# A change to a kernel

A Trainium2 kernel in raw Bass. Each change is traced through the code before it is run; then its result is given, and at the end why.

## The inputs

From the reference program:

~~~python
kernel_name = 'mk_xattn_ffn_d1_seqx_r8_ee8f6a'
~~~

The reference program's inputs, by name, type and shape:

~~~text
x: float32 [4, 256, 128]
ctx_1024: float32 [4, 256, 128]
L0_xattn_Wq: float32 [128, 128]
L0_xattn_bq: float32 [128]
L0_xattn_Wk: float32 [128, 128]
L0_xattn_bk: float32 [128]
L0_xattn_Wv: float32 [128, 128]
L0_xattn_bv: float32 [128]
L0_xattn_Er: float32 [256, 8]
L0_ffn_gate: float32 [128, 8]
L0_ffn_W1: float32 [8, 128, 256]
L0_ffn_b1: float32 [8, 256]
L0_ffn_W2: float32 [8, 256, 128]
L0_ffn_b2: float32 [8, 128]
~~~

## The kernel

This version passes the check below. Parts that the changes do not touch are left out, as marked.

~~~python
from contextlib import ExitStack
import numpy as np
from concourse import bass, mybir
F32 = mybir.dt.float32
I32 = mybir.dt.int32
U32 = mybir.dt.uint32
BF16 = mybir.dt.bfloat16
ALU = mybir.AluOpType
ACT = mybir.ActivationFunctionType
AX = mybir.AxisListType
B, S, D, H, DH = 4, 256, 128, 16, 8
E, HID = 8, 256
P = 128
TILES = B * S // P
ROWS = 8
GROUPS = 4
BLOCK = ROWS * GROUPS
BLOCKS = B * S // BLOCK
PER_BATCH = S // BLOCK
# ... lines 20 to 49 left out
    after = np.where(np.arange(BLOCK)[None, None, :] > row, MASKED, 0.0).astype(np.float32)
# ... lines 51 to 62 left out
WINDOWS = window(PER_BATCH, 0)
def er_windows(er):
# ... lines 65 to 67 left out
    for k in range(PER_BATCH):
# ... lines 69 to 72 left out
ORDER = [(b, k) for b in range(B) for k in range(PER_BATCH)]
# ... lines 74 to 76 left out
JOBS = [[2 * b, 2 * b + 1] for b in range(B)]
# ... lines 78 to 84 left out
STAGES = ([[n] for n in range(PER_BATCH - 2)]
          + [[n, n + 1] for n in range(PER_BATCH - 2, BLOCKS, 2)])
TURN_AT = [[]] + STAGES[:-1]
LAST_TURNS = STAGES[-1]
IN_PARTS = [k >= PARTS_FROM for _, k in ORDER]
def parts_count(n):
    return sum(IN_PARTS[:n + 1])
UNITS_BEFORE = [0]
for _n in range(BLOCKS):
    UNITS_BEFORE.append(UNITS_BEFORE[-1] + len(units_of(_n)))
def by_act(n, c):
    b, k = ORDER[n]
    return c == 1 or b < B - 1 and k in (6, 7) or b and k == 1 or b == B - 1 and k in (0, 2, 3, 5)
BY_ACT = [by_act(_n, c) for _n in range(BLOCKS) for c, _, _ in units_of(_n)]
def copies_count(unit, by_act):
    return sum(who == by_act for who in BY_ACT[:unit + 1])
KV, LN_T, Q, Q_T, ROWS_0, ROWS_1, ROWS_2, ROWS_3, K_LN_T, V_Q = range(10)
FIRST_STEPS = (LN_T, Q, Q_T, KV, ROWS_0, ROWS_1, ROWS_2, ROWS_3)
STEPS = (K_LN_T, V_Q, Q_T, ROWS_0, ROWS_1, ROWS_2, ROWS_3)
ROWS_STEPS = (ROWS_0, ROWS_1, ROWS_2, ROWS_3)
LATE_VARIANCES = 6
DIAGONAL_AT = STEPS.index(Q_T)
POOL_HEADS = 6
VALUES_T, LN2_T, GATE, COUNT = range(4)
VW = 32
WARM = (6, 2, 0, 2, 2, 0, 4, 4)
ER_CHUNKS = tuple((k, k + 1) for k in range(PER_BATCH))
# ... lines 112 to 118 stand in the diff
for _b in range(1, B):
    VALUES_AT[PER_BATCH * _b + 3] = 2 * _b - 1
    if _b > 1:
        VALUES_AT[PER_BATCH * _b + 1] = 2 * _b - 2
TILE_AT = [[] for n in range(BLOCKS)]
for _j in range(B - 1):
    TILE_AT[PER_BATCH * (_j + 1)].append((_j, VALUES_T, 2 * _j))
    TILE_AT[PER_BATCH * (_j + 1) + 3].append((_j, VALUES_T, 2 * _j + 1))
    TILE_AT[PER_BATCH * (_j + 1) + (5 if _j < ROUTED else 6)].append((_j, LN2_T, None))
# ... lines 128 to 134 stand in the diff
    return len(FIRST_STEPS) + len(STEPS) * (b - 1) + STEPS.index(step) + 1
def copied_count(b, step):
    return done_count(b, step) - len(ROWS_STEPS) * b
def tile_count(j, step, u=None):
    return tiles_before(j) + 2 * j + (JOBS[j].index(u) + 1 if step == VALUES_T else len(JOBS[j]) + step)
def tiles_before(j):
    return 2 * j + min(j, ROUTED)
def gates_count(j):
    return 1 + max(0, j - ROUTED + 1)
def build(nc, t):
    ctx = ExitStack()
    with ctx:
        def sb(name, shape, dt=F32):
            return ctx.enter_context(nc.sbuf_tensor(name, shape, dt))
        def ps(name, shape, dt=F32):
            return ctx.enter_context(nc.psum_tensor(name, shape, dt))
        def sem(name):
            return ctx.enter_context(nc.semaphore(name))
        x_sb = sb("x_sb", [P, TILES, D])
        ctxT = sb("ctxT", [D, B * S])
        wqkv = sb("wqkv", [D, 3 * D + 1])
        wqT, wkT, wvT = (wqkv[:, i * D:(i + 1) * D] for i in range(3))
        bk_col = wqkv[:, 3 * D:3 * D + 1]
        bias_all = sb("bias_all", [P, 2, D])
        bq_all, bv_all = bias_all[:, 0, :], bias_all[:, 1, :]
        bq_scaled = sb("bq_scaled", [P, D])
        windows = sb("windows", [P, 2, WINDOWS])
        mask_sb = sb("mask_sb", [ROWS, HP + MASK_W])
        mask_bf = sb("mask_bf", [P, HP + MASK_W], BF16)
        wide = sb("wide", [P, P + ROWS + H])
        ident = wide[:, 0:P]
        row_mask = wide[:, P:P + ROWS]
        head_mask = wide[:, P + ROWS:P + ROWS + H]
        route = sb("route", [P, ROUTE_W])
        tri, ones = route[:, TRI:TRI + P], route[:, ONES:ONES + P]
        base_row, lane_row = route[:, BASE:BASE + E], route[:, LANE:LANE + E]
        full_tiles = route[:, FULL:UPTO].rearrange("p (e m) -> p e m", e=E)
        upto = route[:, UPTO:SLOT].rearrange("p (e f) -> p e f", e=E)
# ... lines 173 to 179 stand in the diff
        var_eps = sb("var_eps", [P, TILES])
        rstd = sb("rstd", [P, TILES])
        minus_half = sb("minus_half", [P, TILES])
        centre = sb("centre", [D, D])
        wqc = sb("wqc", [D, D])
        xT = sb("xT", [D, S])
        kT = sb("kT", [D, B, S])
        v_one = sb("v_one", [P, TILES, H, VW])
        q_sb = sb("q_sb", [P, 2, D])
        qT = sb("qT", [D, 2, P])
        q_expand = sb("q_expand", [P, 2, HALF, 2, ROWS * DH])
        q_mix = sb("q_mix", [P, 2, 2, 2, P // ROWS, HALF, ROWS])
        neg_max = sb("neg_max", [P, 4, GROUPS])
        probs = sb("probs", [P, 4, GROUPS * S])
        probsT = sb("probsT", [P, 3, H, P])
        inv_sum = sb("inv_sum", [P, H])
        pv_sb = sb("pv_sb", [P, 2, H // 4, P])
        attn = sb("attn", [P, H, DH])
        x1 = sb("x1", [P, TILES, D])
        stats2 = sb("stats2", [P, 2, 6])
        mean_var2 = sb("mean_var2", [P, 2, 2])
        var_eps2 = sb("var_eps2", [P, 2])
        rstd2 = sb("rstd2", [P, 2])
        xn2 = sb("xn2", [P, TILES, D])
        xn2T = sb("xn2T", [D, 2, 2, P])
# ... lines 205 to 208 left out
        gate_sum = sb("gate_sum", [P, TILES])
        top_index = sb("top_index", [P, 2, E], U32)
        top_lane = sb("top_lane", [P, 2, TOP])
        chosen = sb("chosen", [P, TILES, TOP, E])
        member = sb("member", [P, TILES, E])
        prior = sb("prior", [P, 2 * ROUTED + 1, E])
        place = sb("place", [P, 2, E])
        placed = sb("placed", [P, 2, TOP, E])
        slot = sb("slot", [P, 2 * ROUTED, TOP])
        slot_at = sb("slot_at", [P, 2 * ROUTED, TOP], U32)
        weighed = sb("weighed", [P, 2 * ROUTED, TOP, E])
        top_gate = sb("top_gate", [P, 2 * ROUTED, TOP])
        over = sb("over", [P, E, TOKENS // P])
        tiles_of = sb("tiles_of", [P, E])
        summed = sb("summed", [P, E, E])
        ends = sb("ends", [P, E])
        jump = sb("jump", [P, E])
        ended = sb("ended", [P, SLOT_TILES, E])
        lane_of = sb("lane_of", [P, SLOT_TILES])
        lane_at = sb("lane_at", [P, SLOT_TILES], I32)
        jumped = sb("jumped", [P, SLOT_TILES, E])
        row_of = sb("row_of", [P, SLOT_TILES])
        row_at = sb("row_at", [P, SLOT_TILES], U32)
        first = sb("first", [P, E])
        shift = sb("shift", [P, E])
# ... lines 234 to 240 stand in the diff
        inv_gate_sum = sb("inv_gate_sum", [P, TILES])
        denom = sb("denom", [P, TILES])
        guarded = sb("guarded", [P, TILES])
        inv_denom = sb("inv_denom", [P, TILES])
        gates = sb("gates", [P, TILES, E])
        zeros = sb("zeros", [P, P + 512], BF16)
        hT = sb("hT", [P, HT_BUFS, 2, S])
        sc = [ps(f"sc{i}", [P, GROUPS, S]) for i in range(2)]
        pt = [ps(f"pt{i}", [P, GROUPS * P]) for i in range(2)]
        tile_ps = ps("tile_ps", [P, 512])
        prep_ps = ps("prep_ps", [P, 512])
        h_ps = [sc[0][:, 2 * i:2 * i + 2, :] for i in range(2)]
        o_ps = [sc[1][:, 2 * i, :].rearrange("p (s d) -> p s d", d=D) for i in range(2)]
        slot_o_ps = [bank[:, 0:2 * D].rearrange("p (s d) -> p s d", d=D) for bank in pt]
        def slot_x_ps(p):
            return sc[1][:, 0, :] if p % 2 and p > 1 else prep_ps[:, (p == 1) * 2 * P:(p == 1) * 2 * P + 2 * P]
        def gate_bank(j):
            return sc[1][:, 2:4, :] if j < ROUTED else prep_ps[:, :].rearrange("p (g n) -> p g n", g=2)
        mix_home = q_mix[:, 0].rearrange("p a s g h r -> p (a s g h r)")
        expand_home = q_expand[:, :].rearrange("p s h a c -> p (s h a c)")
        key_home = kT[:, 0:B - 1, :].rearrange("p b n -> p (b n)")
        IN_MIX, IN_EXPAND, PER_HALF = 7, 3, 3
        def weights(i):
            if i < IN_MIX:
                return mix_home[:, PACK * i:PACK * (i + 1)]
# ... lines 266 to 270 left out
        def slots_home(i, w):
            home, at = (ctxT, i) if i < 8 else (key_home, i - 8) if i < 14 else (xT, i - 14)
            return home[:, D * at:D * (at + w)]
        def slot_rows(i):
            return slots_home(i, 1)
        def store_operands(p):
            w = len(pair_tiles(p))
            return (t["ys"][2 * P * p:2 * P * p + P * w, :].rearrange("(s p) d -> p s d", p=P),
                    slots_home(2 * p, w).rearrange("p (s d) -> p s d", d=D))
# ... lines 280 to 313 left out
            q = qT[rows, s, ROWS * g0:ROWS * g1].rearrange("p (g r) -> p g r", r=ROWS)
            mask = head_mask[rows, HALF * half:HALF * (half + 1)]
            return (q_mix[rows, b % 2, half, s, g0:g1, :, :], q.unsqueeze(2).to_broadcast(shape),
                    mask.unsqueeze(1).unsqueeze(3).to_broadcast(shape))
        def head_operands(b, h):
            rows = slice(DH * h, DH * (h + 1))
            return (q_mix[rows, b % 2, h // HALF, :, :, h % HALF, :].rearrange("p s g r -> p (s g) r"),
                    qT[rows, :, :].rearrange("p s (g r) -> p (s g) r", r=ROWS))
        def rows_operands(b, i, half):
            rows = slice(HP * (1 - half), HP * (2 - half))
            src = prep_bank(b, ROWS_0 + i)[rows, :].rearrange("p (h g r) -> p g h r", h=4, r=ROWS)
            h0 = 4 * (i % 2)
            return q_mix[rows, b % 2, half, i // 2, :, h0:h0 + 4, :], src
        def spread_operands(b, k, half):
            keys = BLOCK * (k + 1)
            rows = slice(HP * half, HP * (half + 1))
            out = windows[rows, half, window(k, 0):window(k + 1, 0)].rearrange("p (g n) -> p g n", g=GROUPS)
            return out, kT[rows, b, 0:keys].unsqueeze(1).to_broadcast([HP, GROUPS, keys])
        x_loaded = sem("x_loaded")
        rest_loaded = sem("rest_loaded")
        const_loaded = sem("const_loaded")
        er_loaded = {k0: sem(f"er_loaded_{k0}") for k0, _ in ER_CHUNKS}
        mask_loaded = sem("mask_loaded")
        wqkv_loaded = sem("wqkv_loaded")
        ctx_loaded = sem("ctx_loaded")
        bias_loaded = sem("bias_loaded")
# ... lines 340 to 345 stand in the diff
        rows_scattered = sem("rows_scattered")
        slots_loaded = [sem(f"slots_loaded_{p}") for p in range(PAIRS)]
        slots_stored = sem("slots_stored")
        result_loaded = [sem(f"result_loaded_{u}") for u in range(2 * ROUTED)]
        stored = sem("stored")
        zeroed = sem("zeroed")
        filled = sem("filled")
        bq_ready = sem("bq_ready")
        var_ready = sem("var_ready")
        rstd_ready = sem("rstd_ready")
        centre_ready = sem("centre_ready")
        wq_done = sem("wq_done")
        wq_centred = sem("wq_centred")
        k0_done = sem("k0_done")
        probs_zeroed = sem("probs_zeroed")
        prep_done = sem("prep_done")
        prep_copied = sem("prep_copied")
        rows_copied = sem("rows_copied")
        expanded0 = sem("expanded0")
        expanded = sem("expanded")
        mask_zeroed = sem("mask_zeroed")
        mask_ready = sem("mask_ready")
        first_spread = sem("first_spread")
        spread = [sem(f"spread_{k}") for k in range(PER_BATCH)]
        k0_copied = sem("k0_copied")
# ... lines 371 to 389 left out
        tile_done = sem("tile_done")
        tile_copied = sem("tile_copied")
# ... lines 392 to 418 left out
        def _(sp):
            x_in = t["x"].rearrange("b (s p) d -> p (b s) d", p=P)
            out = t["out"].rearrange("b (s p) d -> p (b s) d", p=P)
            sp.dma_start(x_sb[:, 0:2, :], x_in[:, 0:2, :]).then_inc(x_loaded, 16)
            sp.dma_start(wqkv[:, :], t["wqkv"]).then_inc(wqkv_loaded, 16)
            def er_load(k0, k1):
                c0, c1 = window(k0, 0), window(k1, 0)
                sp.dma_start(windows[HP:P, 0, c0:c1], t["er"][:, c0:c1]).then_inc(er_loaded[k0], 16)
                sp.dma_start(windows[0:HP, 1, c0:c1], t["er"][:, c0:c1]).then_inc(er_loaded[k0], 16)
            def spread_keys(b, k):
                for half in range(2):
                    sp.dma_start(*spread_operands(b, k, half)).then_inc(spread[k], 16)
            def diagonal(b):
                sp.wait_ge(prep_copied, copied_count(b, Q_T))
                for h in range(POOL_HEADS, H):
                    sp.dma_start(*head_operands(b, h)).then_inc(diagonal_loaded, 16)
            def store(b):
                sp.dma_start(out[:, 2 * b:2 * b + 2, :], x1[:, 2 * b:2 * b + 2, :]).then_inc(stored, 16)
            for k0, k1 in ER_CHUNKS[:ER_FIRST]:
                er_load(k0, k1)
            sp.dma_start(x_sb[:, 2:TILES, :], x_in[:, 2:TILES, :]).then_inc(rest_loaded, 16)
            sp.wait_ge(k0_copied, 1)
            for k in range(1, PER_BATCH):
                if k >= ER_FIRST:
                    er_load(*ER_CHUNKS[k])
                spread_keys(0, k)
            for n in range(BLOCKS - PER_BATCH):
                b, k = ORDER[n + PER_BATCH]
                sp.wait_ge(scores_done, n + 1)
                if n % PER_BATCH == 0:
                    sp.wait_ge(prep_copied, copied_count(b, K_LN_T))
                spread_keys(b, k)
                if b > 1 and k == DIAGONAL_AT:
                    diagonal(b)
                if n == 1:
# ... lines 454 to 461 stand in the diff
                                 nothing).then_inc(slots_cleared, 16)
            sp.wait_ge(lane_ready, 1)
            sp.wait_ge(prep_done, done_count(B - 1, ROWS_3))
            sp.wait_ge(scores_done, (B - 1) * PER_BATCH)
            sp.wait_ge(rows_scattered, 16 * 2 * TOP * ROUTED)
            for i in range(SLOT_TILES):
                if i == IN_MIX + IN_EXPAND:
                    sp.wait_ge(scores_done, BLOCKS - 3)
                lane = sp.value_load(lane_at[0:1, i:i + 1], min_val=0, max_val=E - 1)
                sp.dma_start(weights(i), t["packed"][bass.ds(lane, 1), :, :].rearrange("e p f -> (e p) f")
                             ).then_inc(weights_loaded[i // 2], 16)
            for part in range(PACKED_PARTS):
                e0, e1 = E // PACKED_PARTS * part, E // PACKED_PARTS * (part + 1)
                sp.dma_start(packed[:, e0:e1, :], t["packed"][e0:e1].rearrange("e p f -> p e f")
                             ).then_inc(packed_loaded[part], 16)
            for p in range(PAIRS):
                sp.wait_ge(slot_out_copied, p + 1)
                sp.dma_start(*store_operands(p)).then_inc(slots_stored, 16)
            sp.wait_ge(added, E)
            store(ROUTED)
            for b in range(ROUTED):
                sp.wait_ge(combined, 2 * b + 2)
                store(b)
            sp.wait_ge(added, 2 * E)
            store(B - 1)
            sp.wait_ge(stored, 16 * B)
        @block.gpsimd
        def _(pool):
# ... lines 490 to 524 left out
            expand(1)
            heads(0, 1)
            def first_power(i, u0, u1):
                pool.wait_ge(var_ready, i + 1)
                pool.tensor_tensor(rstd[:, u0:u1], var_eps[:, u0:u1], minus_half[:, u0:u1], ALU.pow
                                   ).then_inc(rstd_ready, 1)
            first_power(1, 2, 4)
            def scatter(j):
                pool.wait_ge(slot_ready, j + 1)
                if j == 0:
                    pool.wait_ge(slots_cleared, 16)
                for u in JOBS[j]:
                    for k in range(TOP):
                        pool.indirect_dma_start(t["xs"], bass.IndirectOffsetOnAxis(slot_at[:, u, k:k + 1], 0),
                                                xn2[:, u, :], None).then_inc(rows_scattered, 16)
                pool.wait_ge(rows_scattered, 16 * 2 * TOP * (j + 1))
            def load_slots(p):
                for i in pair_tiles(p):
                    pool.indirect_dma_start(slot_rows(i), None, t["xs"],
                                            bass.IndirectOffsetOnAxis(row_at[:, i:i + 1], 0)
                                            ).then_inc(slots_loaded[p], 16)
            for b in range(1, B):
                expand(2 * b)
                if b == 1:
                    heads(1, 0)
                expand(2 * b + 1)
# ... lines 551 to 556 stand in the diff
            for j in range(ROUTED):
                scatter(j)
            power(B - 2)
            pool.wait_ge(row_ready, 1)
            pool.wait_ge(prep_done, done_count(B - 1, ROWS_3))
            pool.wait_ge(scores_done, (B - 1) * PER_BATCH)
            for p in range(PAIRS):
                load_slots(p)
            for p in range(PAIRS):
                pool.wait_ge(slots_loaded[p], 16 * len(pair_tiles(p)))
            power(B - 1)
            pool.wait_ge(result_ready, 1)
            pool.wait_ge(slots_stored, 16 * PAIRS)
            for u in range(2 * ROUTED):
                for k in range(TOP):
                    at = TOP * u + k
                    pool.indirect_dma_start(gathered(u, k), None, t["ys"],
                                            bass.IndirectOffsetOnAxis(result_at[:, at:at + 1], 0)
                                            ).then_inc(result_loaded[u], 16)
        @block.tensor
        def _(pe):
            def prep(b, step):
                out_ps = prep_bank(b, step)
                if step == KV:
                    pe.wait_ge(ctx_loaded, 16)
                    pe.wait_ge(wqkv_loaded, 16)
# ... lines 583 to 585 left out
                elif step == LN_T:
# ... lines 587 to 590 left out
                elif step == Q:
# ... lines 592 to 596 left out
                elif step == K_LN_T:
# ... lines 598 to 600 left out
                    if PER_BATCH * (b - 1) in COUNT_AT:
                        pe.wait_ge(tile_copied, tiles_before(COUNT_AT[PER_BATCH * (b - 1)] + 1))
# ... lines 603 to 605 left out
                elif step == V_Q:
# ... lines 607 to 613 left out
                elif step == Q_T:
# ... lines 615 to 617 left out
                else:
# ... lines 619 to 622 left out
                    elif b > 0:
                        pe.wait_ge(prep_copied, copied_count(b, Q_T))
                    elif i > 1:
# ... lines 626 to 635 left out
            def scores(n):
                b, k = ORDER[n]
                s = k // PER_TILE
                if n == FIRST_BLOCK[2 * b + s]:
# ... lines 640 to 647 left out
                    elif b < 2:
# ... lines 649 to 655 left out
                elif n == 1:
                    pe.wait_ge(heads0_ready, 2)
                elif n == FIRST_BLOCK[1]:
# ... lines 659 to 680 left out
                                       mask_bf[:, 0:HP], masks.rearrange("p (g c) -> p g c", g=2),
                                       start=False, stop=True, tile_position=(0, HP * half), skip_group_check=True)
                    if IN_PARTS[n] and g == 1:
                        mm.then_inc(first_scored, 1)
                mm.then_inc(scores_done, 1)
            def turn(n):
                pe.wait_ge(exp_done, n + 1)
                for c, key0, keys in units_of(n):
                    unit = UNITS_BEFORE[n] + c
                    if unit >= 2 and BY_ACT[unit - 2]:
                        pe.wait_ge(act_copied, copies_count(unit - 2, True))
                    elif unit >= 2:
                        pe.wait_ge(turned_copied, copies_count(unit - 2, False))
                    elif unit == 1:
                        pe.wait_ge(rows_copied, 4)
                        pe.wait_ge(half2_copied, 3)
                    m = together(n)
                    for i in range(GROUPS // m):
                        mm = pe.transpose(pt[unit % 2][0:m * keys, i * P:(i + 1) * P],
                                          probs[:, n % 4, m * i * pitch(n) + key0:m * i * pitch(n) + key0 + m * keys],
                                          ident)
                    mm.then_inc(turned, 1)
            def values(u):
                b, s = divmod(u, 2)
                last_unit = UNITS_BEFORE[LAST_BLOCK[u] + 1] - 1
                pe.wait_ge(turned_copied, copies_count(last_unit, False))
                if u:
                    pe.wait_ge(act_copied, copies_count(last_unit, True))
                if s == 0 and b > 1:
                    pe.wait_ge(tile_copied, tiles_before(b - 1) + (2 if b - 1 < ROUTED else 0))
                if u == 0:
                    pe.wait_ge(filled, 3)
                else:
                    pe.wait_ge(pv_used, u)
                pe.wait_ge(prep_copied, copied_count(b, value_step(b)))
                for m in range(H // 4):
                    for c in range(s + 1):
                        for q in range(4):
                            mm = pe.matmul(tile_ps[VW * q:VW * (q + 1), P * m:P * (m + 1)],
                                           v_one[:, 2 * b + c, 4 * m + q, :], probsT[:, s + c, 4 * m + q, :],
                                           start=(c == 0), stop=(c == s), tile_position=(0, VW * q))
                mm.then_inc(pv_done, 1)
            def tile(j, step, u):
                last = JOBS[j][-1]
                if step == VALUES_T:
                    pe.wait_ge(pv_copied, u + 1)
                    if u % 2 == 0 and j:
                        pe.wait_ge(tile_copied, tiles_before(j))
                    for m in range(H // 4):
                        mm = pe.transpose(tile_ps[:, P * m:P * (m + 1)], pv_sb[:, u % 2, m, :], ident)
                elif step == LN2_T:
                    if j == B - 2:
                        pe.wait_ge(pv_copied, last + 2)
                    pe.wait_ge(xn2_ready, j + 1)
                    for i, u in enumerate(JOBS[j]):
                        mm = pe.transpose(tile_ps[:, P * i:P * (i + 1)], xn2[:, u, :], ident)
                elif step == GATE:
                    pe.wait_ge(tile_copied, tiles_before(j) + 1)
                    pe.wait_ge(gate_loaded, 16)
                    for i in range(len(JOBS[j])):
                        mm = pe.matmul(tile_ps[:, E * i:E * (i + 1)], xn2T[:, j % 2, i, :], gate_sb[:, :],
                                       start=True, stop=True)
                elif step == COUNT:
                    pe.wait_ge(rows_copied, 4 * (j + 3))
                    pe.wait_ge(chosen_ready, j + 1)
                    width = len(JOBS[j]) * E
                    pe.matmul(prep_ps[:, 0:width], tri, member[:, JOBS[j][0]:last + 1, :].rearrange("p t e -> p (t e)"),
                              start=True, stop=False)
                    mm = pe.matmul(prep_ps[:, 0:width], ones,
                                   prior[:, JOBS[j][0]:last + 1, :].rearrange("p t e -> p (t e)"),
                                   start=False, stop=True)
                    if j == ROUTED - 1:
                        mm = pe.matmul(prep_ps[:, width:width + E], ones, prior[:, last + 1, :],
                                       start=True, stop=True)
                mm.then_inc(tile_done, 1)
            def turn_slots(p):
# ... lines 757 to 759 left out
                if p == 0:
                    pe.wait_ge(rows_copied, 4 * B)
                elif p < 3:
                    pe.wait_ge(slots_copied, p)
                elif p == 3:
# ... lines 765 to 767 left out
                for s, i in enumerate(pair_tiles(p)):
                    mm = pe.transpose(slot_x_ps(p)[:, P * s:P * (s + 1)], slot_rows(i), ident)
                mm.then_inc(slots_turned, 1)
            def slot_hidden(p):
# ... lines 772 to 777 left out
                for s, i in enumerate(pair_tiles(p)):
# ... lines 779 to 782 left out
            def slot_expert(p):
# ... lines 784 to 789 left out
                for s, i in enumerate(pair_tiles(p)):
                    for c in range(2):
                        mm = pe.matmul(slot_o_ps[p % 2][:, s, :], hT[:, p % HT_BUFS, s, P * c:P * (c + 1)],
                                       weights(i)[:, HID + D * c:HID + D * (c + 1)], start=(c == 0), stop=(c == 1))
                mm.then_inc(slot_out_done, 1)
            def turn_gates(j):
# ... lines 796 to 798 left out
                elif j == ROUTED:
# ... lines 800 to 803 left out
                for i, u in enumerate(JOBS[j]):
                    mm = pe.transpose(gate_bank(j)[0:E, 0, P * i:P * (i + 1)], gates[:, u, :], ident)
                mm.then_inc(gates_turned, 1)
            def add_bias(j):
                pe.wait_ge(gates_copied, j + 1)
                pe.wait_ge(b2_loaded, 16)
                for i in range(len(JOBS[j])):
                    mm = pe.matmul(gate_bank(j)[:, 0, D * i:D * (i + 1)], gatesT[:, i, :], b2_sb[:, :],
# ... lines 812 to 827 left out
            def expert(i):
# ... lines 829 to 832 left out
                elif i == 1:
                    pe.wait_ge(bias_added, ROUTED)
                else:
                    pe.wait_ge(added, i - 1)
                for s in range(2):
                    for c in range(2):
                        mm = pe.matmul(o_ps[i % 2][:, s, :], hT[:, (i + PAIRS) % HT_BUFS, c, s * P:(s + 1) * P],
                                       packed[:, e, HID + D * c:HID + D * (c + 1)], start=(c == 0), stop=(c == 1))
                mm.then_inc(expert_done, 1)
            def keep_clock(count, bank=sc[0]):
                for _ in range(count):
                    pe.matmul(bank[:, 0:2, :].rearrange("p g n -> p (g n)"), zeros[:, 0:P], zeros[:, P:],
                              start=True, stop=True)
            pe.wait_ge(zeroed, 1)
            keep_clock(WARM[0])
            prep(0, LN_T)
            keep_clock(WARM[1])
            pe.wait_ge(wqkv_loaded, 16)
            pe.wait_ge(centre_ready, 1)
            pe.matmul(sc[0][:, 2, 0:D], centre[:, :], wqT[:, :], start=True, stop=True).then_inc(wq_done, 1)
            pe.wait_ge(ctx_loaded, 16)
            pe.matmul(k0_ps, wkT[:, :], ctxT[:, 0:S], start=True, stop=True).then_inc(k0_done, 1)
            for i, step in enumerate((Q, Q_T, KV, ROWS_0, ROWS_1)):
                prep(0, step)
                keep_clock(WARM[2 + i])
            for i, stage in enumerate(STAGES):
                for n in stage:
                    scores(n)
# ... lines 861 to 868 stand in the diff
                    for b, step in PREP_AT[stage[0]]:
                        prep(b, step)
                if stage[-1] in VALUES_AT:
                    values(VALUES_AT[stage[-1]])
                if i == 0:
# ... lines 874 to 884 stand in the diff
                    for b, step in PREP_AT[n]:
                        prep(b, step)
                    for j, step, u in TILE_AT[n]:
                        tile(j, step, u)
            j = B - 1
            turn_slots(0)
            turn_slots(1)
            turn(BLOCKS - 2)
            slot_hidden(0)
            slot_hidden(1)
            turn(BLOCKS - 1)
            tile(j - 1, GATE, None)
            tile(j, VALUES_T, TILES - 2)
            turn_slots(2)
            turn_slots(3)
            values(TILES - 1)
            slot_expert(0)
            for p in range(2, PAIRS):
                slot_hidden(p)
                if p + 2 < PAIRS:
                    turn_slots(p + 2)
                slot_expert(p - 1)
                (add_bias if p % 2 else turn_gates)((p - 2) // 2)
                if p == 2:
                    tile(j, VALUES_T, TILES - 1)
# ... lines 910 to 916 left out
            for i in range(1, 2 * E):
# ... lines 918 to 920 left out
                if i == 4:
                    turn_gates(B - 1)
                if i == 5:
                    add_bias(B - 1)
        @block.scalar
        def _(act):
# ... lines 927 to 931 left out
            act.dma_start(ctxT[:, S:B * S], t["ctxT"][:, S:B * S]).then_inc(rest_loaded, 16)
            def rows_out(b, i):
                act.wait_ge(prep_done, done_count(b, ROWS_0 + i))
                out, src = rows_operands(b, i, 0)
                last = act.activation(out, src, ACT.Copy)
                if b or i == 0:
                    out, src = rows_operands(b, i, 1)
                    last = act.activation(out, src, ACT.Copy)
                last.then_inc(rows_copied, 1)
            def act_out(n):
                for c, _, _ in units_of(n):
                    if by_act(n, c):
                        u = TILE_OF[n]
                        act.wait_ge(turned, UNITS_BEFORE[n] + c + 1)
                        if u >= 2 and n < FIRST_BLOCK[u] + 2:
                            act.wait_ge(pv_done, u - 1)
                        if n == FIRST_BLOCK[1]:
                            act.wait_ge(probs_zeroed, 2)
                        for out, src in turned_operands(n, c):
                            last = act.activation(out, src, ACT.Copy)
                        last.then_inc(act_copied, 1)
            def exponents(n, turns):
                if IN_PARTS[n]:
                    act.wait_ge(first_max_ready, parts_count(n))
                else:
                    act.wait_ge(max_ready, n + 1)
                if n >= 4:
# ... lines 959 to 968 stand in the diff
                    last = act.activation(probs[:, n % 4, g * pitch(n):g * pitch(n) + keys],
                                          sc[n % 2][:, g, 0:keys], ACT.Exp, bias=neg_max[:, n % 4, g:g + 1])
                last.then_inc(exp_done, 1)
            def values_out(u):
                act.wait_ge(pv_done, u + 1)
                act.activation(pv_sb[:, u % 2, :, :].rearrange("p m n -> p (m n)"), tile_ps[:, :], ACT.Copy
                               ).then_inc(pv_copied, 1)
            def gate_exponents(j):
                act.wait_ge(top_ready, j + 1)
                for u in JOBS[j]:
                    last = act.activation(gate_exp[:, u, :], logits[:, u, :], ACT.Exp, bias=neg_top[:, u:u + 1],
                                          accum_out=gate_sum[:, u:u + 1])
                last.then_inc(gate_exp_ready, 1)
            def slot_relu(p):
                act.wait_ge(slot_h_done, p + 1)
                if p >= HT_BUFS:
                    act.wait_ge(slot_out_done, p - HT_BUFS + 1)
                for s, i in enumerate(pair_tiles(p)):
                    for c in range(2):
                        last = act.activation(hT[:, p % HT_BUFS, s, P * c:P * (c + 1)],
                                              h_ps[p % 2][:, s, P * c:P * (c + 1)], ACT.Relu,
                                              bias=weights(i)[:, 2 * HID + c:2 * HID + c + 1])
                last.then_inc(slot_relu_done, 1)
            def relu(i):
                e = i % E
# ... lines 994 to 1005 left out
            act.activation(wqc[:, :], sc[0][:, 2, 0:D], ACT.Copy).then_inc(wq_centred, 1)
# ... lines 1007 to 1018 left out
            for i, stage in enumerate(STAGES):
                for n in stage[:-1]:
                    exponents(n, [])
                if stage[0] in ROWS_FIRST:
                    for b, step in PREP_AT[stage[0]]:
                        rows_out(b, step - ROWS_0)
                exponents(stage[-1], TURN_AT[i][:1])
# ... lines 1026 to 1032 left out
                if stage[0] not in ROWS_FIRST:
                    for b, step in PREP_AT[stage[0]]:
                        if step in ROWS_STEPS:
                            rows_out(b, step - ROWS_0)
                for n in stage[1:]:
                    for b, step in PREP_AT[n]:
                        if step in ROWS_STEPS:
                            rows_out(b, step - ROWS_0)
                if stage[0] in GATE_AT:
                    gate_exponents(GATE_AT[stage[0]])
# ... lines 1043 to 1046 left out
            values_out(TILES - 1)
            for p in range(2, PAIRS):
                slot_relu(p)
                if p == 2:
                    gate_exponents(B - 2)
# ... lines 1052 to 1054 left out
            gate_exponents(B - 1)
# ... lines 1056 to 1058 left out
        def _(dve):
# ... lines 1060 to 1064 left out
            def prep_out(b, step):
# ... lines 1066 to 1069 left out
                elif step == KV:
                    values_in(0, src[:, S:2 * S]).then_inc(prep_copied, 1)
                elif step == Q:
                    dve.wait_ge(rstd_ready, 1)
                    queries_in(0, src[:, 0:S]).then_inc(prep_copied, 1)
                elif step == K_LN_T:
                    dve.tensor_scalar(kT[:, b, :], src[:, 0:S], bk_col, None, ALU.add)
                    dve.tensor_copy(xT[:, :], src[:, S:2 * S]).then_inc(prep_copied, 1)
                elif step == V_Q:
# ... lines 1079 to 1081 left out
                elif step == Q_T:
                    if b in (1, 2):
                        dve.wait_ge(heads_ready, 4 * b - 2)
                    elif b:
# ... lines 1086 to 1149 left out
            def norm2(j):
                dve.wait_ge(rstd2_ready, j + 1)
                for i, u in enumerate(JOBS[j]):
# ... lines 1153 to 1155 left out
            def tile_out(j, step, u):
# ... lines 1157 to 1160 left out
                elif step == LN2_T:
                    dve.tensor_copy(xn2T[:, j % 2, :, :].rearrange("p t n -> p (t n)"), tile_ps[:, 0:w * P]
                                    ).then_inc(tile_copied, 1)
                elif step == GATE:
# ... lines 1165 to 1174 left out
                elif step == COUNT:
# ... lines 1176 to 1249 left out
                link(dve.tensor_tensor(denom[:, u0:u1], picked_sum[:, u0:u1], inv_gate_sum[:, u0:u1], ALU.mult))
                link(dve.tensor_scalar(guarded[:, u0:u1], denom[:, u0:u1], 1e-12, None, ALU.max))
                link(dve.reciprocal(inv_denom[:, u0:u1], guarded[:, u0:u1]))
                for u in range(u0, u1):
                    last = dve.tensor_scalar(gates[:, u, :], picked[:, u, :], inv_gate_sum[:, u:u + 1],
                                             inv_denom[:, u:u + 1], ALU.mult, ALU.mult)
                last.then_inc(gates_ready, 1)
                if j0 < ROUTED:
                    dve.wait_ge(gates_ready, gates_count(j0))
                    link(dve.tensor_tensor(weighed[:, :, :, :], chosen[:, u0:u1],
                                           gates[:, u0:u1, :].unsqueeze(2).to_broadcast(shape), ALU.mult))
                    dve.tensor_reduce(top_gate[:, u0:u1, :], weighed[:, :, :, :], AX.X, ALU.add)
            def slots_out(p):
                dve.wait_ge(slots_turned, p + 1)
                if p >= 2:
                    dve.wait_ge(slot_h_done, p - 1)
                w = len(pair_tiles(p))
                dve.tensor_copy(slots_T[:, p % 2, 0:w, :].rearrange("p s n -> p (s n)"), slot_x_ps(p)[:, 0:w * P]
                                ).then_inc(slots_copied, 1)
            def slot_experts_out(p):
                dve.wait_ge(slot_out_done, p + 1)
                for s, i in enumerate(pair_tiles(p)):
                    last = dve.tensor_copy(slot_rows(i), slot_o_ps[p % 2][:, s, :])
                last.then_inc(slot_out_copied, 1)
            def gates_out(j):
# ... lines 1275 to 1281 stand in the diff
                u0, w = JOBS[j][0], len(JOBS[j])
                dve.tensor_tensor(x1[:, u0:u0 + w, :].rearrange("p t d -> p (t d)"),
                                  gate_bank(j)[:, 0, :], x1[:, u0:u0 + w, :].rearrange("p t d -> p (t d)"), ALU.add
                                  ).then_inc(bias_added, 1)
            def combine(u):
                dve.wait_ge(bias_added, u // 2 + 1)
                dve.wait_ge(result_loaded[u], 16 * TOP)
                for k in range(TOP):
                    last = dve.scalar_tensor_tensor(out=x1[:, u, :], in0=gathered(u, k),
                                                    scalar=top_gate[:, u, k:k + 1], in1=x1[:, u, :],
                                                    op0=ALU.mult, op1=ALU.add)
                    if k + 1 < TOP:
                        link(last)
                last.then_inc(combined, 1)
            def add_expert(i):
                d, e = divmod(i, E)
                if e == 0:
                    dve.wait_ge(gates_ready, gates_count(ROUTED + d))
                    dve.wait_ge(bias_added, ROUTED + d + 1)
                if i:
                    dve.wait_ge(added, i)
                dve.wait_ge(expert_done, i + 1)
                for s, u in enumerate(JOBS[ROUTED + d]):
                    last = dve.scalar_tensor_tensor(out=x1[:, u, :], in0=o_ps[i % 2][:, s, :],
                                                    scalar=gates[:, u, e:e + 1], in1=x1[:, u, :],
                                                    op0=ALU.mult, op1=ALU.add)
# ... lines 1308 to 1318 left out
            dve.tensor_scalar(centre[:, :], ident, 1.0 / D, None, ALU.subtract).then_inc(centre_ready, 1)
# ... lines 1320 to 1336 left out
            for i, stage in enumerate(STAGES):
                for n in stage:
# ... lines 1339 to 1342 left out
                if stage[0] in COUNT_AT:
                    tile_out(COUNT_AT[stage[0]], COUNT, None)
                for m in TURN_AT[i][:1]:
                    turned_out(m)
                if stage[0] in GATE_AT:
                    tile_out(GATE_AT[stage[0]], GATE, None)
                for b, step in PREP_AT[stage[0]]:
# ... lines 1350 to 1354 left out
                if stage[0] == LATE_VARIANCES:
                    variances(4, TILES)
                for n in stage:
# ... lines 1358 to 1361 left out
                for n in stage[1:]:
                    for b, step in PREP_AT[n]:
                        if step not in ROWS_STEPS:
                            prep_out(b, step)
                for n in stage:
                    for j, step, u in TILE_AT[n]:
                        tile_out(j, step, u)
                if stage[0] == TABLES_AT:
                    slot_table()
                if stage[0] == TABLES_AT + 2:
                    row_table()
                if stage[0] == TABLES_AT + 4:
                    pick(0, ROUTED - 1)
            j = B - 1
# ... lines 1376 to 1384 left out
            for p in range(2, PAIRS):
# ... lines 1386 to 1389 left out
                if p == 2:
                    tile_out(j, VALUES_T, TILES - 1)
                    choose(B - 2)
                if p == 3:
                    pick(B - 2, B - 2)
# ... lines 1395 to 1403 left out
            for i in range(1, 2 * E):
# ... lines 1405 to 1408 left out
                if i == 5:
                    gates_out(B - 1)
                if i == 6:
                    bias_out(B - 1)
# ... lines 1413 to 1415 left out
def kernel(x, ctx_1024, L0_xattn_Wq, L0_xattn_bq, L0_xattn_Wk, L0_xattn_bk, L0_xattn_Wv, L0_xattn_bv,
# ... lines 1417 to 1420 left out
    arrays = {
        "x": a(x),
        "ctxT": a(np.asarray(ctx_1024).reshape(B * S, D).T),
        "wqkv": np.concatenate([np.asarray(L0_xattn_Wq).T, np.asarray(L0_xattn_Wk).T, np.asarray(L0_xattn_Wv).T,
                                np.asarray(L0_xattn_bk).reshape(D, 1)], axis=1),
        "bias": np.concatenate([np.asarray(L0_xattn_bq), np.asarray(L0_xattn_bv)]).reshape(1, 2 * D),
# ... lines 1427 to 1432 left out
        "b2": a(L0_ffn_b2),
# ... lines 1434 to 1438 left out
    t["xs"] = nc.dram_tensor("slot_in", (E * TOKENS, D), F32, kind="Internal").ap()
    t["ys"] = nc.dram_tensor("slot_out", (SLOT_TILES * P, D), F32, kind="Internal").ap()
    t["out"] = nc.dram_tensor("out", (B, S, D), F32, kind="ExternalOutput").ap()
# ... lines 1442 to 1444 left out
~~~

## The check

Each version is built for the chip and then run in the instruction-level simulator with its race detector on. The run must end, and the outputs must be finite and agree with the reference within bounds. A version can fail by a data race, a semaphore race, a deadlock, NaN or inf, wrong values, a read of memory that it has not written, or a refusal by the build. The simulator fills memory that was never written with NaN and refuses most reads of bytes that still belong to an earlier tile.

## Change 1, to the kernel above

~~~diff
--- before.py
+++ after.py
@@ -112,7 +112,7 @@
 ER_FIRST = 3
 PREP_AT = [[] for n in range(BLOCKS)]
 for _b in range(1, B):
-    for _i, _step in enumerate(STEPS):
+    for _i, _step in zip((0, 1, 2, 4, 5, 6, 7), STEPS):
         PREP_AT[PER_BATCH * (_b - 1) + _i].append((_b, _step))
 ROWS_FIRST = {PER_BATCH * _b + 4 for _b in range(1, B - 1)}
 VALUES_AT = {5: 0, BLOCKS - 1: TILES - 2}
@@ -128,7 +128,7 @@
 GATE_AT = {PER_BATCH * (_j + 1) + 6: _j for _j in range(ROUTED)}
 COUNT_AT = {PER_BATCH * (_j + 2): _j for _j in range(ROUTED)}
 NORM_AT = {n: j for n in range(BLOCKS) for j, step, u in TILE_AT[n] if step == LN2_T}
-TABLES_AT = PER_BATCH * (B - 1)
+TABLES_AT = PER_BATCH * (B - 1) + 2
 def done_count(b, step):
     if b == 0:
         return FIRST_STEPS.index(step) + 1
@@ -173,7 +173,7 @@
         slot_row, slot_base = route[:, SLOT:SLOT_ROW], route[:, SLOT_ROW:ROW]
         part_col = route[:, ROW:ROW + 1]
         packed = sb("packed", [P, E, PACK])
-        b2_sb = sb("b2_sb", [E, D])
+        b2_sb = sb("b2_sb", [P, D])
         gate_sb = sb("gate_sb", [D, E])
         stats = sb("stats", [P, TILES, 6])
         mean_var = sb("mean_var", [P, TILES, 2])
@@ -234,7 +234,7 @@
         moved = sb("moved", [P, 2 * ROUTED * TOP, E])
         result = sb("result", [P, 2 * ROUTED * TOP])
         result_at = sb("result_at", [P, 2 * ROUTED * TOP], U32)
-        gatesT = sb("gatesT", [E, 2, P])
+        gatesT = sb("gatesT", [P, 2, P])
         slots_T = sb("slots_T", [D, 2, 2, P])
         picked = sb("picked", [P, TILES, E])
         picked_sum = sb("picked_sum", [P, TILES])
@@ -340,6 +340,7 @@
         gate_loaded = sem("gate_loaded")
         route_loaded = sem("route_loaded")
         b2_loaded = sem("b2_loaded")
+        bias_zeroed = sem("bias_zeroed")
         packed_loaded = [sem(f"packed_loaded_{part}") for part in range(PACKED_PARTS)]
         weights_loaded = [sem(f"weights_loaded_{p}") for p in range(PAIRS)]
         slots_cleared = sem("slots_cleared")
@@ -454,8 +455,9 @@
                     sp.dma_start(gate_sb[:, :], t["gate"]).then_inc(gate_loaded, 16)
                 if n == 3:
                     sp.dma_start(route[:, :], t["const_route"]).then_inc(route_loaded, 16)
-                if n == 5:
-                    sp.dma_start(b2_sb[:, :], t["b2"]).then_inc(b2_loaded, 16)
+                if n == 12:
+                    sp.wait_ge(bias_zeroed, 2)
+                    sp.dma_start(b2_sb[0:E, :], t["b2"]).then_inc(b2_loaded, 16)
                 if n == 8:
                     nothing = zeros[:, 0:512].bitcast(F32).unsqueeze(1).to_broadcast([P, E * TOKENS * D // P // 256, 256])
                     sp.dma_start(t["xs"].rearrange("(p r) d -> p (r d)", p=P).rearrange("p (r c) -> p r c", c=256),
@@ -551,6 +553,8 @@
                 if b == 1:
                     heads(1, 1)
                     first_power(2, 4, TILES)
+                    pool.memset(b2_sb[:, :], 0.0).then_inc(bias_zeroed, 1)
+                    pool.memset(gatesT[:, :, :], 0.0).then_inc(bias_zeroed, 1)
                 else:
                     power(b - 2)
                     diagonal(b)
@@ -861,8 +865,6 @@
                 if i == 0:
                     prep(0, ROWS_2)
                     prep(0, ROWS_3)
-                if stage[0] in COUNT_AT:
-                    tile(COUNT_AT[stage[0]], COUNT, None)
                 if stage[0] in GATE_AT:
                     tile(GATE_AT[stage[0]], GATE, None)
                 if stage[0] in ROWS_FIRST:
@@ -874,11 +876,16 @@
                     keep_clock(WARM[-1], sc[1])
                 for m in TURN_AT[i][:1]:
                     turn(m)
-                if stage[0] not in ROWS_FIRST:
+                if stage[0] in COUNT_AT:
+                    tile(COUNT_AT[stage[0]], COUNT, None)
+                elif stage[0] not in ROWS_FIRST:
                     for b, step in PREP_AT[stage[0]]:
                         prep(b, step)
                 for m in TURN_AT[i][1:]:
                     turn(m)
+                if stage[0] in COUNT_AT:
+                    for b, step in PREP_AT[stage[0]]:
+                        prep(b, step)
                 for j, step, u in TILE_AT[stage[0]]:
                     tile(j, step, u)
                 for n in stage[1:]:
@@ -959,10 +966,12 @@
                     act.wait_ge(turned, UNITS_BEFORE[n - 3])
                 keys = BLOCK * (ORDER[n][1] + 1)
                 for g in range(GROUPS):
+                    if g == 2 and n in VALUES_AT and VALUES_AT[n] % 2:
+                        values_out(VALUES_AT[n])
                     if g == 2:
                         for m in turns:
                             act_out(m)
-                    if g == 2 and n in VALUES_AT:
+                    if g == 2 and n in VALUES_AT and VALUES_AT[n] % 2 == 0:
                         values_out(VALUES_AT[n])
                     if g == 2 and IN_PARTS[n]:
                         act.wait_ge(max_ready, n + 1)
@@ -1275,7 +1284,9 @@
                 dve.wait_ge(gates_turned, j + 1)
                 if j:
                     dve.wait_ge(bias_done, j)
-                dve.tensor_copy(gatesT[:, :, :], gate_bank(j)[0:E, 0, :].rearrange("p (t n) -> p t n", n=P)
+                if j == 0:
+                    dve.wait_ge(bias_zeroed, 2)
+                dve.tensor_copy(gatesT[0:E, :, :], gate_bank(j)[0:E, 0, :].rearrange("p (t n) -> p t n", n=P)
                                 ).then_inc(gates_copied, 1)
             def bias_out(j):
                 dve.wait_ge(bias_done, j + 1)
~~~

### Trace

1. Hunks in order.
- `PREP_AT`: ROWS_0..3 of batch b move from offsets 3..6 to 4..7.
- `TABLES_AT`: 24 becomes 26.
- `b2_sb` and `gatesT`: from E to P partitions, same bytes per partition.
- New semaphore `bias_zeroed`.
- SP: the `b2` load moves from n == 5 to n == 12, waits `bias_zeroed` 2 and writes rows 0:E.
- Pool: two memsets at b == 1, one increment each.
- PE: COUNT leaves the stage head and follows the first `turn`. In a COUNT stage the preps follow the second `turn`.
- ACT: odd `values_out` goes before `act_out`.
- DVE: `gates_out` waits `bias_zeroed` when j == 0 and writes `gatesT[0:E]`.

2. Constants. PER_BATCH is 8 and BLOCKS is 32. ROUTED's line is left out, but `store(ROUTED)` after `added` E and `store(B - 1)` after 2E give ROUTED = 2. STAGES are [0]..[5], [6,7], [8,9], ..., [30,31]. GATE_AT is {14:0, 22:1}, COUNT_AT is {16:0, 24:1}, and VALUES_AT is 5:0, 11:1, 17:2, 19:3, 25:4, 27:5, 31:6. The tables now fall at 26, 28 and 30, all stage heads, so `slot_table`, `row_table` and `pick` are each still emitted once.

3. Preps, first batch. For b = 1: K_LN_T at 0, V_Q 1, Q_T 2, nothing at 3, ROWS_0 4, ROWS_1 5, ROWS_2 6, ROWS_3 7. The order is unchanged, so `done_count` and `copied_count` still hold. Block 7 is in stage [6,7]. PE issues ROWS_3 in `for n in stage[1:]`, and ACT calls `rows_out` in its own `for n in stage[1:]`. `scores(8)` comes one stage later on PE, so its row wait can be met from work already queued.

4. Preps, middle batch. For b = 2, ROWS_0 is at 12, in ROWS_FIRST. PE issues it ahead of the turns; ACT copies it between `exponents(12)` and `exponents(13)`. ROWS_FIRST previously handled ROWS_1; is the index still right? `step - ROWS_0` gives 0, and the rows branch asks for `prep_copied` of Q_T, which was issued at block 10. The `elif stage[0] not in ROWS_FIRST` prevents a second issue. ROWS_1 is at 13, ROWS_2 at 14, ROWS_3 at 15. For b = 3 they end at 23. No prep overflows into block 24, and PREP_AT[24] stays empty.

5. COUNT(0), stage [16,17]. PE is now scores 16 and 17, `values(2)`, `turn(14)`, COUNT, `turn(15)`, K_LN_T of b = 3, `tile(1, VALUES_T, 2)`, V_Q. COUNT waits `rows_copied` 4*3 = 12. ACT reaches 12 at the end of its stage 14, from ROWS_3 queued by PE before scores(16). So `prep_ps` is free of readers when COUNT writes it.

6. Can COUNT wait on something behind it on DVE? DVE runs `tile_out(..., COUNT, ...)` before `turned_out(14)`. PE's `turn(14)` waits `exp_done` 15 and copies of `unit - 2`. A third unit in one block would need a copy of block 14 itself. `units_of` is left out; 256 keys with at most 128 transposed rows give c = 0 and 1, so `unit - 2` belongs to block 13, turned in stage 14. No cycle forms there.

7. `turn(15)` now precedes K_LN_T, while DVE's prep_out of K_LN_T may stand before its `turned_out(15)`. `turn(15)` needs block 14 copied. By `by_act`, k = 6 with b = 1 is all ACT, done inside `exponents(17, [14])` at g == 2. From DVE, those exponents wait only for maxima of blocks 16 and 17. The DVE max lines are left out; the first `for n in stage` loop precedes COUNT and is the evident place, but this is not printed. PE passes `turn(15)`, then K_LN_T waits `tile_copied` `tiles_before(1)` = 3, that is LN2_T, GATE, COUNT. DVE supplies the third before prep_out. The overwrite of `prep_ps` by K_LN_T is ordered after the COUNT read.

8. COUNT(1), stage [24,25]. `values(4)` now precedes COUNT. It waits `tile_copied` `tiles_before(1) + 2` = 5, supplied by GATE(1) at 22, so it does not need COUNT(1). `pv_used` 4 comes from tile VALUES_T of 3 at block 19. `turn(22)` needs `exp_done` 23 and block 21's copies. COUNT waits `rows_copied` 16, reached with ROWS_3 at 23. `turn(23)` follows, and no prep. COUNT still precedes TILE_AT[24], so the `tile_done` sequence is the same as before.

9. ACT reorder. For u = 1, 3, 5 (blocks 11, 19, 27) `values_out` goes before `act_out`. PE issues `values(u)` before `turn` in that stage. `values(3)` needs ACT's copies through block 15, made in stage 16, and `values(5)` those through 23, made in stage 24. None is the `act_out` now behind it. `pv_sb[u % 2]` was last read by the VALUES_T transpose of u - 2, earlier on PE; the Trainium skill's TensorE page states matmuls complete in program order, so `pv_done` covers it. Even u keeps the old order.

10. Tables. Pool's `scatter(0)`, `scatter(1)` and `power(2)` come before `row_ready`. Does DVE need `power(2)` before a table is made? `norm2(2)` belongs to LN2_T at block 30. `slot_table` ends stage 26 and `row_table` stage 28, both earlier on DVE. `pick(0, 1)` at the end of stage 30 still precedes `choose(2)` and the first `gates_out`. SP's `lane_ready` wait and Pool's `row_ready` wait block nothing the main loop needs after 28. Table bodies are left out; only their position on the same queue changed.

11. Zeroing. Pool memsets after `first_power(2, 4, TILES)`, which waits `var_ready` 3, given by `variances(4, TILES)` at DVE stage 6. SP's wait at n == 12 follows `scores_done` 13, so Pool's dependence lies well before it and no ring closes. `bias_zeroed` gets exactly two increments of 1, and both waits ask for 2, the full total.

12. Readers. `add_bias` now contracts over 128 rows. `b2_sb` rows 8..127 are zero from the memset and rows 0..7 come from the DMA; SP waited for the memset and PE waits `b2_loaded` 16. `gatesT` rows 8..127 are memset. PE has no direct wait on `bias_zeroed`, which raises the question of an unordered read. `gates_copied` comes from DVE, which first waited `bias_zeroed` 2, so the chain Pool, DVE, PE orders it. For j > 0 the rows stay zero, since DVE writes only `gatesT[0:E]`, and `bias_done` guards reuse. Extra products are 0 * 0, adding nothing.

13. Legality. Pool memsets are in SBUF. DVE copies E partitions, 2*128 elements on each side. The matmul has K = 128, M = 128, N = 128. The Bass allocator reserved the bytes on all partitions before, so space does not grow. One semaphore is added.

14. Weighing. No certain fault was found. The riskiest new access is PE's read of `gatesT` rows 8..127, closed by `dve.wait_ge(bias_zeroed, 2)` ahead of the copy that increments `gates_copied`. The riskiest new order is `turn(15)` before K_LN_T, closed by ACT's copy of block 14 inside `exponents(17, ...)`; a remaining doubt rests on unprinted DVE lines. The forecast is a pass.

Verdict before the run: it passes the check (chance of passing: 82 in 100).

### Result

The version failed with a data race.

~~~text
PsumBankConflict: PSUM bank conflict (core 0): PE WRITE(tile_ps) and the earlier DVE READ(tile_ps) both use PSUM bank 6, partitions 0-31, and nothing orders them: the earlier instruction is DVE instruction #106 and engine PE is only synchronized with DVE instructions through #105.
Prior Instruction I-2849 : DVE TensorCopy wait:S[tile_done]>=4 out=[dt.float32@logits_set:[[64, 128], [1, 16]]] in=[dt.float32@tile_ps_set:[[512, 128], [1, 16]]]  update:S[tile_copied]++1
Current Instruction I-1228 :  PE Matmult wait:S[prep_copied]>=6 out=[dt.float32@tile_ps_set:[[512, 32], [1, 128]]] in=[dt.float32@probsT_set:[[6144, 128], [1, 128]], dt.float32@v_one_set+1024:[[4096, 128], [1, 32]]] start_tensor_calc=True stop_tensor_calc=True tile_size=(128, 32) tile_position=(0, 0) 
  Fi
~~~

## Trying a fix

The earlier access is DVE instruction #106, which reads `tile_ps` into `logits` after `tile_done` 4. That is `tile_count(0, GATE, None)`, batch 0's gate read in stage 14. The current access is a PE matmul after `prep_copied` 6, with `v_one` offset 1024 = 2*16*32 and `probsT` offset 0, so it is `values(2)` in stage 16. PE knows DVE only through #105; the message is cut after "Fi". `values` waits for `tile_copied` only under `b > 1`, so `values(2)` has no such wait. Before the change, COUNT(0) stood ahead of it and waited `chosen_ready` 1, which likely follows the gate read. Moving COUNT behind the first `turn` set off the fault. The repair can make `values(2)` wait for the gate's `tile_copied`, number 2. Extending the existing condition gives that and keeps COUNT's new place; `values(4)` and `values(6)` already wait.

~~~diff
--- before.py
+++ after.py
@@ -711,5 +711,5 @@
                 if u:
                     pe.wait_ge(act_copied, copies_count(last_unit, True))
-                if s == 0 and b > 1:
+                if s == 0 and b > 0:
                     pe.wait_ge(tile_copied, tiles_before(b - 1) + (2 if b - 1 < ROUTED else 0))
                 if u == 0:
~~~

For `values(2)` the wait becomes `tile_copied` 0 + 2: LN2_T gives 1 and the gate copy, #106, gives 2. DVE makes that copy in stage 14, without needing `values(2)`, so no ring forms. Increment 3 follows COUNT(0), which PE issues after this wait, so it cannot race. No space or semaphore is added. The remaining risk is a second ordering that the old COUNT also supplied, hidden in left-out lines, or a fault in the moved tables. Chance of passing: 85 in 100.

The patched version passed the check.

The run confirms that the patched version has no reported race, and that the second ordering which the forecast feared does not show; it was not run on a chip. The patch cures the fault: `values(2)` now waits for the logits copy. It gives up only the unsafe overlap of that write with the copy, and no part of the change. The run tested all hunks together, so it proves none alone. That the `chosen_ready` wait covered the copy remains a guess at left-out lines.

## Why change 1 failed

The rule is in the Trainium skill's PSUM page: two engines on one bank and quadrant must be ordered, and an overlap raises `PSUM_COLLISION` with wrong reads. The early write would also replace the logits. Before the change, COUNT's wait ahead of `values(2)` likely gave that order (the lines that raise `chosen_ready` are not printed); no printed wait in `values` did. Whether the accesses meet on a chip was not run.

The trace in hindsight. The gap is in step 5. It wrote the order "scores 16 and 17, `values(2)`, `turn(14)`, COUNT", then tested only `rows_copied` and `prep_ps`. It never named `chosen_ready`, the other wait of the moved block, and never asked what protects `tile_ps` in `values(2)`.

Step 8 named the `tile_copied` wait of `values(4)` and found 5, but only to see that it does not need COUNT(1). It did not ask what the wait protects, nor look at b = 1, where the printed `b > 1` drops it. `GATE_AT` with 14: 0 and `VALUES_AT` with 17: 2 show a DVE read of `tile_ps` followed by a PE write with no `tile_copied` wait between.

Step 14 ranked the `gatesT` read and `turn(15)` as the risks. Neither is reported, and the patched version passes with both left as they were. Its forecast of a pass was wrong, because the weighing left out the gap in step 5.

To carry over. When a block with waits is moved later on an engine, list each wait it held and check every instruction it now follows, including the trips that a guard such as `b > 1` exempts, for any access, in PSUM or elsewhere, that only those waits ordered.
